# A change to a kernel

A Trainium2 kernel in Tile for eight cores. Each change is traced through the code before it is run; then its result is given, and at the end why.

## The inputs

From the reference program:

~~~python
kernel_name = 'mk_seq_preln_d2_jaxref_r8_b7c2e4'
~~~

The reference program's inputs, by name, type and shape, before any split over the cores:

~~~text
L0_attn_x: bfloat16 [8, 1024, 128]
L0_attn_Wq: bfloat16 [256, 128]
L0_attn_Wkv_down: bfloat16 [64, 128]
L0_attn_Wk_up: bfloat16 [256, 64]
L0_attn_Wv_up: bfloat16 [256, 64]
L0_attn_Wo: bfloat16 [128, 256]
L0_ffn_gate_w: bfloat16 [14, 128]
L0_ffn_w1: bfloat16 [14, 128, 256]
L0_ffn_b1: bfloat16 [14, 256]
L0_ffn_w2: bfloat16 [14, 256, 128]
L0_ffn_b2: bfloat16 [14, 128]
L1_attn_Wq: bfloat16 [128, 128]
L1_attn_Wk: bfloat16 [128, 128]
L1_attn_Wv: bfloat16 [128, 128]
L1_attn_Wo: bfloat16 [128, 128]
L1_ffn_router_w: bfloat16 [8, 128]
L1_ffn_W1: bfloat16 [8, 128, 512]
L1_ffn_b1: bfloat16 [8, 512]
L1_ffn_W2: bfloat16 [8, 512, 128]
L1_ffn_b2: bfloat16 [8, 128]
~~~

## The kernel

This version passes the check below.

~~~python
import math
from concourse import mybir, bass
import concourse.tile as tile
F32 = mybir.dt.float32
BF = mybir.dt.bfloat16
U32 = mybir.dt.uint32
I32 = mybir.dt.int32
F16 = mybir.dt.float16
AF = mybir.ActivationFunctionType
ALU = mybir.AluOpType
AX = mybir.AxisListType
ET = mybir.EngineType
SIZES = (2, 2, 2, 1, 1)
NG = len(SIZES)
TM = max(SIZES)
GM = 128 * TM
MAIN = (("A", 0), ("A", 1), ("M", 0), ("A", 2), ("M", 1), ("A", 3), ("A", 4), ("M", 2), ("M", 3), ("M", 4))
CAP = 1280
FLAG_CAP = CAP
FLAG_OK = 65536
CSH = 0.5
def input_shard_spec():
    return {"L0_attn_x": (("core_a", "core_b", "hbm"), None, None)}
class K:
    pass
def kernel(tc, ins, outs):
    nc = tc.nc
    with (
        tc.tile_pool(name="wt", bufs=1) as wt,
        tc.tile_pool(name="sb", bufs=2) as sb,
        tc.tile_pool(name="big", bufs=3, space=bass.MemoryType.PSUM) as pbig,
        tc.tile_pool(name="pod", bufs=1, space=bass.MemoryType.PSUM) as pod,
        tc.tile_pool(name="pacc", bufs=1, space=bass.MemoryType.PSUM) as pacc,
        tc.tile_pool(name="pmisc", bufs=3, space=bass.MemoryType.PSUM) as pmisc,
        tc.tile_pool(name="dr", bufs=2, space=bass.MemoryType.DRAM) as dr,
    ):
        body(tc, nc, ins, outs, wt, sb, pbig, pod, pacc, pmisc, dr)
class Pace:
    def __init__(self):
        self.free = dict(a=0.0, p=0.0, d=0.0)
        self.live = []
    def add(self, gen, at=None, bias=0.0, overlap=False):
        e = K()
        e.gen, e.bias, e.overlap = gen, bias, overlap
        e.ready = self.now() if at is None else at
        self.live.append(e)
        return e
    def now(self):
        return self.free["a"]
    def step(self):
        e = min(self.live, key=lambda x: x.ready - x.bias)
        c = next(e.gen, None)
        if c is None:
            self.live.remove(e)
            return e
        act, pe, dve, lat = c
        t = e.ready
        start = t
        for r, d in (("p", pe), ("d", dve), ("a", act)):
            if d:
                start = max(t, self.free[r])
                self.free[r] = t = start + d
        e.ready = start if e.overlap else t + 0.35 + lat
        return e
def drain(*secs):
    live = list(secs)
    while live:
        live = [s for s in live if next(s, None) is not None]
def chain(*gens):
    for g in gens:
        yield from g
def body(tc, nc, ins, outs, wt, sb, pbig, pod, pacc, pmisc, dr):
    V, S, G, T, Y = nc.vector, nc.scalar, nc.gpsimd, nc.tensor, nc.sync
    def misc(shape=None, dt=F32):
        t = pmisc.tile([128, 512], F32, name="misc", tag="misc")
        return t if dt == F32 else t[:].bitcast(dt)
    x_bf = wt.tile([128, 8, 128], BF, name="x_bf")
    xin = ins["L0_attn_x"][0].rearrange("(t p) d -> p t d", p=128)
    for i in range(2):
        Y.dma_start(out=x_bf[:, 4 * i:4 * i + 4], in_=xin[:, 4 * i:4 * i + 4])
    def load(name, shape, src, q, pool=None, tag=None):
        t = (pool or wt).tile(shape, BF, name=name, **({"tag": tag} if tag else {}))
        q.dma_start(out=t[:], in_=src)
        return t
    wkd_n = load("wkd_n", [64, 128], ins["L0_attn_Wkv_down"][:, :], S)
    wku_n = load("wku_n", [128, 2, 64], ins["L0_attn_Wk_up"].rearrange("(c m) r -> m c r", m=128), S)
    wq_n = load("wq_n", [128, 2, 128], ins["L0_attn_Wq"].rearrange("(c m) d -> m c d", m=128), S)
    wvu_n = load("wvu_n", [128, 2, 64], ins["L0_attn_Wv_up"].rearrange("(c m) r -> m c r", m=128), S)
    idf = wt.tile([128, 128], F32, name="idf")
    idb = wt.tile([128, 128], BF, name="idb")
    G.memset(idf[:], 0.0)
    G.affine_select(out=idf[:], in_=idf[:], compare_op=ALU.not_equal, fill=1.0, base=0,
                    pattern=[[-1, 128]], channel_multiplier=1)
    V.tensor_copy(idb[:], idf[:])
    mhalf = wt.tile([128, 8], F32, name="mhalf")
    G.memset(mhalf[:], -0.5)
    def ln(x, n, outp, eps=1e-5):
        st = sb.tile([128, 8, 6], F32, name="stt", tag="st")
        mv = sb.tile([128, 8, 2], F32, name="mv", tag="mv")
        rs = sb.tile([128, 8], F32, name="rs", tag="rs")
        for t in range(n):
            V.bn_stats(st[:, t], x[:, t])
        for t in range(n):
            V.bn_aggr(mv[:, t], st[:, t])
        V.tensor_scalar(rs[:, :n], mv[:, :n, 1], eps, None, ALU.add)
        G.tensor_tensor(rs[:, :n], rs[:, :n], mhalf[:, :n], ALU.pow)
        for t in range(n):
            V.tensor_scalar(outp[:, t], x[:, t], mv[:, t, 0:1], rs[:, t:t + 1], ALU.subtract, ALU.mult)
    def transposed(name, srcs, kp, dst_shape, dt=BF, copy=V.tensor_copy):
        p = misc([128, 512], BF)
        off = 0
        for s_ in srcs:
            r = s_.shape[0]
            T.transpose(p[:kp, off:off + r], s_, idb[:r, :r])
            off += r
        d = wt.tile(dst_shape, dt, name=name)
        copy(d[:], p[:kp, :off])
        return d
    xn = sb.tile([128, 8, 128], BF, name="xn", tag="D", bufs=1)
    xnT = sb.tile([128, 1024], BF, name="xnT", tag="C", bufs=1)
    qT = wt.tile([128, 2, 1024], BF, name="qT")
    kT = wt.tile([128, 2, 1024], BF, name="kT")
    latT = sb.tile([64, 1024], BF, name="latT", tag="at")
    v33 = wt.tile([128, 8, 8, 33], BF, name="v33")
    rall = wt.tile([128, 8, 8], F32, name="rall")
    qms = [wt.tile([128, 8, GM], BF, name="qm%d" % i) for i in range(2)]
    G.memset(qms[0][:], 0.0)
    def qmask(g, eng):
        s = st[g]
        s.qm = qms[g % 2]
        for j in range(4):
            r = slice(32 * j, 32 * j + 32)
            eng.tensor_copy(s.qm[r].rearrange("p (c j) n -> p c j n", c=2)[:, :, j, :s.n], qT[r, :, s.q0:s.q0 + s.n])
    st = []
    for g in range(NG):
        s = K()
        s.g, s.tg, s.t0 = g, SIZES[g], sum(SIZES[:g])
        s.n, s.q0, s.tail, s.late = 128 * s.tg, 128 * s.t0, g >= 2, g >= 3
        s.posted = s.lin_state = s.lin_done = s.routed = False
        s.x3 = wt.tile([128, s.tg, 128], F32, name="x3_%d" % g)
        s.n3b = wt.tile([128, s.tg, 128], BF, name="n3b_%d" % g)
        s.lg = wt.tile([128, s.tg, 8], F32, name="lg8_%d" % g)
        s.oh1 = wt.tile([128, s.tg, 8], BF, name="oh1_%d" % g)
        s.ob = wt.tile([128, s.tg, 128], BF, name="ob%d" % g)
        s.ev = wt.tile([128, 8, s.n], BF, name="ev%d" % g)
        st.append(s)
    for hf in range(2):
        ln(x_bf[:, 4 * hf:4 * hf + 4], 4, xn[:, 4 * hf:4 * hf + 4])
        if hf == 0:
            wkdT = transposed("wkdT", [wkd_n[:]], 128, [128, 64], copy=S.copy)
            wkuT = transposed("wkuT", [wku_n[:, 0], wku_n[:, 1]], 64, [64, 256], copy=S.copy)
            wqT = transposed("wqT", [wq_n[:, 0], wq_n[:, 1]], 128, [128, 256], copy=S.copy)
            wvuT = transposed("wvuT", [wvu_n[:, 0], wvu_n[:, 1]], 64, [64, 256], copy=S.copy)
    G.memset(v33[:, :, :, 32:33], 1.0)
    G.memset(qms[1][:], 0.0)
    for hf in range(2):
        cs = slice(512 * hf, 512 * hf + 512)
        p = misc([128, 512], BF)
        for t in range(4):
            T.transpose(p[:, t * 128:(t + 1) * 128], xn[:, 4 * hf + t], idb[:])
        V.tensor_copy(xnT[:, cs], p[:, :512])
        p = misc([128, 512])
        T.matmul(p[:64, :], wkdT[:], xnT[:, cs], start=True, stop=True)
        S.copy(latT[:, cs], p[:64, :])
        for c in range(2):
            p = misc([128, 512])
            T.matmul(p[:], wqT[:, c * 128:(c + 1) * 128], xnT[:, cs], start=True, stop=True)
            S.copy(qT[:, c, cs], p[:])
            p = misc([128, 512])
            T.matmul(p[:], wkuT[:, c * 128:(c + 1) * 128], latT[:, cs], start=True, stop=True)
            V.tensor_copy(kT[:, c, cs], p[:])
        if hf == 0:
            qmask(0, V)
    def vproj(tp):
        p = misc([128, 512])
        for u in range(2):
            t = 2 * tp + u
            T.matmul(p[:, u * 256:(u + 1) * 256], latT[:, t * 128:(t + 1) * 128], wvuT[:], start=True, stop=True)
        V.tensor_copy(v33[:, 2 * tp:2 * tp + 2, :, :32], p[:].rearrange("p (u h m) -> p u h m", u=2, m=32))
    w1_n = wt.tile([128, 14, 256], BF, name="w1_n")
    V.tensor_copy(w1_n[0:1, 0, 0:1], xn[0:1, 0, 0:1])
    Y.dma_start(out=w1_n[:], in_=ins["L0_ffn_w1"].rearrange("e d f -> d e f"))
    b1_n = sb.tile([128, 4096], BF, name="b1_n", tag="wb0")
    G.memset(b1_n[:], 0.0)
    Y.dma_start(out=b1_n[0:1, :3584], in_=ins["L0_ffn_b1"].rearrange("e f -> (e f)").unsqueeze(0))
    wo_n = load("wo_n", [128, 256], ins["L0_attn_Wo"][:, :], Y)
    gw_n = load("gw_n", [14, 128], ins["L0_ffn_gate_w"][:, :], Y)
    w2_n = load("w2_n", [128, 14, 2, 128], ins["L0_ffn_w2"].rearrange("e (c f) d -> f e c d", f=128), Y)
    b2_n = load("b2_n", [14, 128], ins["L0_ffn_b2"][:, :], Y)
    lw_n = {}
    for nm in ("Wq", "Wk", "Wv", "Wo"):
        lw_n[nm] = load("l" + nm, [128, 128], ins["L1_attn_" + nm][:, :], Y)
    rw_n = load("rw_n", [8, 128], ins["L1_ffn_router_w"][:, :], Y)
    W1_n = load("W1_n", [128, 8, 512], ins["L1_ffn_W1"].rearrange("e d f -> d e f"), Y)
    B1_n = sb.tile([128, 4096], BF, name="B1_n", tag="wb0")
    G.memset(B1_n[:], 0.0)
    Y.dma_start(out=B1_n[0:1, :], in_=ins["L1_ffn_b1"].rearrange("e f -> (e f)").unsqueeze(0))
    W2_n = load("W2_n", [128, 8, 4, 128], ins["L1_ffn_W2"].rearrange("e (c f) d -> f e c d", f=128), Y)
    B2_n = load("B2_n", [8, 128], ins["L1_ffn_b2"][:, :], Y)
    B2z = wt.tile([128, 1024], BF, name="B2z")
    G.memset(B2z[:], 0.0)
    Y.dma_start(out=B2z[0:1, :], in_=ins["L1_ffn_b2"].rearrange("e d -> (e d)").unsqueeze(0))
    tri = wt.tile([128, 128], BF, name="tri")
    G.memset(tri[:], 1.0)
    G.affine_select(out=tri[:], in_=tri[:], compare_op=ALU.is_ge, fill=0.0, base=0,
                    pattern=[[1, 128]], channel_multiplier=-1)
    negc = wt.tile([128, 128], BF, name="negc")
    G.memset(negc[:], -1.0 / 128.0)
    posc = wt.tile([128, 128], BF, name="posc")
    G.memset(posc[:], 1.0 / (128.0 * CSH))
    mone = wt.tile([128, 8], F32, name="mone")
    G.memset(mone[:], -1.0)
    ebase = wt.tile([128, 32], F32, name="ebase")
    G.memset(ebase[:], math.e)
    iota = wt.tile([128, 16], F32, name="iota")
    G.iota(iota[:], pattern=[[1, 16]], base=0, channel_multiplier=0, allow_small_or_imprecise_dtypes=True)
    bd9 = wt.tile([128, 16, 9], F32, name="bd9")
    G.memset(bd9[:], 1.0)
    G.affine_select(out=bd9[:], in_=bd9[:], compare_op=ALU.is_ge, fill=0.0, base=0,
                    pattern=[[-8, 16], [0, 9]], channel_multiplier=1)
    G.affine_select(out=bd9[:], in_=bd9[:], compare_op=ALU.is_ge, fill=0.0, base=7,
                    pattern=[[8, 16], [0, 9]], channel_multiplier=-1)
    rvar = wt.tile([128, 4], F32, name="rvar")
    V.tensor_reduce(rvar[:], bd9[:, :, 0].rearrange("p (r j) -> p j r", j=4), AX.X, ALU.add)
    io_f = sb.tile([128, 1024], F32, name="io_f", tag="at")
    G.iota(io_f[:], pattern=[[1, 1024]], base=0, channel_multiplier=0, allow_small_or_imprecise_dtypes=True)
    slots = wt.tile([128, 1024], F16, name="slots")
    G.tensor_copy(slots[:], io_f[:])
    iop = wt.tile([128, 8], F32, name="iop")
    G.iota(iop[:], pattern=[[128, 8]], base=0, channel_multiplier=1, allow_small_or_imprecise_dtypes=True)
    ioe = wt.tile([128, 8], F32, name="ioe")
    G.iota(ioe[:], pattern=[[128, 8]], base=0, channel_multiplier=0, allow_small_or_imprecise_dtypes=True)
    tris = wt.tile([128, 128], BF, name="tris")
    G.memset(tris[:], 1.0)
    G.affine_select(out=tris[:], in_=tris[:], compare_op=ALU.is_gt, fill=0.0, base=0,
                    pattern=[[1, 128]], channel_multiplier=-1)
    ones = wt.tile([128, 128], BF, name="ones")
    G.memset(ones[:], 1.0)
    lstate0 = wt.tile([128, 16, 9], F32, name="lstate")
    lst = [lstate0]
    G.memset(lstate0[:], 0.0)
    W = K()
    def late_weights():
        for tp in range(1, 4):
            vproj(tp)
            yield (0, .5, .6, 0)
        W.woT = transposed("woT", [wo_n[:, 0:128], wo_n[:, 128:256]], 128, [128, 256])
        yield (0, .25, .35, 0)
        W.gT = transposed("gT", [gw_n[:]], 128, [128, 14], F32)
        yield (0, .25, .35, 0)
        W.w1 = w1_n
        yield from absorb(w1_n, b1_n, 3584)
    def late_weights2():
        W.lqT = transposed("lqT", [lw_n["Wq"][:]], 128, [128, 128])
        W.lkT = transposed("lkT", [lw_n["Wk"][:]], 128, [128, 128])
        yield (0, .25, .35, 0)
        W.lkvT = transposed("lkvT", [lw_n["Wk"][:], lw_n["Wv"][:]], 128, [128, 256])
        yield (0, .25, .35, 0)
        W.loT = transposed("loT", [lw_n["Wo"][:]], 128, [128, 128])
        W.rT = transposed("rT", [rw_n[:]], 128, [128, 8], F32)
        yield (0, .25, .35, 0)
        W.W1 = W1_n
        yield from absorb(W1_n, B1_n, 4096)
    def absorb(src, brow, ne):
        sf = src[:].rearrange("p e f -> p (e f)")
        for o in range(0, ne, 512):
            p = misc([128, 512])
            T.matmul(p[:], negc[:], sf[:, o:o + 512], start=True, stop=False)
            T.matmul(p[:], posc[:], brow[:, o:o + 512], start=False, stop=True)
            V.tensor_tensor(sf[:, o:o + 512], sf[:, o:o + 512], p[:], ALU.add)
            yield (0, .55, .6, 0)
    scale = 32 ** -0.5
    def wide(s):
        return pbig.tile([128, 512], F32, name="wide", tag="big") if s.late else misc()
    def ecopy(s, out, in_):
        (S.copy if s.tail else V.tensor_copy)(out, in_)
    def attention(g):
        s = st[g]
        tg, n = s.tg, s.n
        s.an = sb.tile([128, TM, 8, 32], BF, name="an", tag="an")
        S.preload_act_table_set("exp_and_others")
        hs = 8 // tg
        hh_ = hs // 2
        state = K()
        def pv(c, kt, hf, P):
            if kt == 0 and hf == 0:
                state.od = pod.tile([128, 8, 33], F32, name="od", tag="od")
            od = state.od[:].rearrange("p (t h) m -> p t h m", t=tg)
            for u in range(hh_):
                h = hf * hh_ + u
                for t in range(tg):
                    T.matmul(od[:, t, h], P[:, u, t * 128:(t + 1) * 128], v33[:, kt, hs * c + h],
                             start=(kt == 0 and h == 0 and t == 0), stop=kt == 7, skip_group_check=True)
            if kt == 7 and hf == 1:
                r = rall[:, (s.t0 + c) if tg == 2 else s.t0].rearrange("p (t h) -> p t h", t=tg)
                V.reciprocal(r, od[:, :, :, 32])
                V.tensor_tensor(s.an[:, :tg, hs * c:hs * c + hs], od[:, :, :, :32],
                                r.unsqueeze(3).to_broadcast([128, tg, hs, 32]), ALU.mult)
        q = []
        for c in range(tg):
            for kt in range(8):
                for hf in range(2):
                    sp = pbig.tile([128, hh_, n], F32, name="sp", tag="big")
                    h0 = hs * c + hf * hh_
                    T.matmul(sp[:], kT[:, h0 // 4, kt * 128:(kt + 1) * 128], s.qm[:, h0:h0 + hh_, :n], start=True, stop=True)
                    P = sb.tile([128, hh_, n], BF, name="P", tag="P", bufs=6)
                    S.activation(P[:], sp[:], AF.Exp, scale=scale)
                    q.append((c, kt, hf, P))
                    if len(q) > 3:
                        pv(*q.pop(0))
                    yield (.49, .36, .03, 0)
                if c == tg - 1 and kt == 1 and g + 1 < NG:
                    qmask(g + 1, G)
        for a in q:
            pv(*a)
    def routing(lg, n):
        mx = sb.tile([128, TM, 8], F32, name="mx", tag="mx")
        ix = sb.tile([128, TM, 8], U32, name="ix", tag="ix")
        for t in range(n):
            V.max(mx[:, t], lg[:, t])
        for t in range(n):
            V.max_index(ix[:, t], mx[:, t], lg[:, t])
        return mx, ix
    def logits(s, n, gT, E, res, lg=None):
        tg = s.tg
        p = misc()
        for t in range(tg):
            T.transpose(p[:, t * 128:(t + 1) * 128], n[:, t], idf[:])
        nT = sb.tile([128, GM], F32, name="nT", tag="nT")
        ecopy(s, nT[:, :s.n], p[:, :s.n])
        res.nT = nT
        yield (0, .15 * tg, .17 * tg, 0)
        p = misc()
        for t in range(tg):
            T.matmul(p[:, t * E:(t + 1) * E], nT[:, t * 128:(t + 1) * 128], gT[:], start=True, stop=True)
        if lg is None:
            lg = sb.tile([128, TM, E], F32, name="lg", tag="lg%d" % E)
        V.tensor_copy(lg[:, :tg], p[:, :tg * E].rearrange("p (t e) -> p t e", e=E))
        res.lg = lg
        yield (0, .05, .1, 0)
    def post(g):
        s = st[g]
        tg, n = s.tg, s.n
        p = misc(dt=BF)
        for t in range(tg):
            for c in range(2):
                T.transpose(p[:, (c * tg + t) * 128:(c * tg + t + 1) * 128],
                            s.an[:, t, 4 * c:4 * c + 4].rearrange("p h m -> p (h m)"), idb[:])
        aT = sb.tile([128, 2, GM], BF, name="aT", tag="aT")
        V.tensor_copy(aT[:, :, :n], p[:, :2 * n].rearrange("p (c n) -> p c n", c=2))
        yield (0, .15 * tg, .2 * tg, 0)
        p = misc()
        for t in range(tg):
            for c in range(2):
                T.matmul(p[:, t * 128:(t + 1) * 128], aT[:, c, t * 128:(t + 1) * 128],
                         W.woT[:, c * 128:(c + 1) * 128], start=c == 0, stop=c == 1)
        s.x1 = sb.tile([128, TM, 128], F32, name="x1", tag="x1", bufs=3)
        V.tensor_tensor(s.x1[:, :tg], p[:, :n].rearrange("p (t d) -> p t d", d=128), x_bf[:, s.t0:s.t0 + tg], ALU.add)
        yield (0, .15 * tg, .2 * tg, 0)
        s.n1 = sb.tile([128, TM, 128], F32, name="nrm", tag="nrm", bufs=4)
        ln(s.x1, tg, s.n1)
        yield (0, 0, .55 * tg + .1, 1.0)
        r = K()
        yield from logits(s, s.n1, W.gT, 14, r)
        s.n1c = sb.tile([128, GM], BF, name="nTc", tag="nTc", bufs=3)
        V.tensor_scalar(s.n1c[:, :n], r.nT[:, :n], CSH, None, ALU.add)
        mx, ix = routing(r.lg, tg)
        ex = sb.tile([128, TM, 15], F32, name="ex", tag="ex")
        exx = ex[:, :tg]
        V.tensor_tensor(exx[:, :, :14], r.lg[:, :tg], mx[:, :tg, 0:1].to_broadcast([128, tg, 14]), ALU.subtract)
        V.tensor_tensor(exx[:, :, 14:15], mx[:, :tg, 1:2], mx[:, :tg, 0:1], ALU.subtract)
        S.activation(exx, exx, AF.Tanh, scale=0.5)
        oh = sb.tile([128, 2, TM, 14], F32, name="oh", tag="oh")
        for k in range(2):
            V.tensor_tensor(oh[:, k, :tg], iota[:, None, :14].to_broadcast([128, tg, 14]),
                            ix[:, :tg, k:k + 1].to_broadcast([128, tg, 14]), ALU.is_equal)
        yield (.1, 0, .15 * tg + .4, 0)
        z = sb.tile([128, TM, 4], F32, name="z", tag="z")
        zz = z[:, :tg]
        dn = sb.tile([128, TM, 15], F32, name="dn", tag="dn")
        V.tensor_scalar(dn[:, :tg], exx, -1.0, 1.0, ALU.mult, ALU.add)
        V.reciprocal(dn[:, :tg], dn[:, :tg])
        V.scalar_tensor_tensor(exx, exx, 1.0, dn[:, :tg], ALU.add, ALU.mult)
        yield (0, 0, .6, 0)
        V.tensor_reduce(zz[:, :, 1], exx[:, :, :14], AX.X, ALU.add)
        V.tensor_scalar(zz[:, :, 2:3], exx[:, :, 14:15], 1.0, None, ALU.add)
        V.scalar_tensor_tensor(zz[:, :, 2:3], zz[:, :, 1:2], 1e-10, zz[:, :, 2:3], ALU.mult, ALU.max)
        V.reciprocal(zz[:, :, 2], zz[:, :, 2])
        V.tensor_tensor(zz[:, :, 3:4], zz[:, :, 2:3], exx[:, :, 14:15], ALU.mult)
        for k in range(2):
            V.tensor_tensor(oh[:, k, :tg], oh[:, k, :tg], zz[:, :, 2 + k:3 + k].to_broadcast([128, tg, 14]), ALU.mult)
        ws = sb.tile([128, TM, 14], BF, name="ws", tag="ws")
        V.tensor_tensor(ws[:, :tg], oh[:, 0, :tg], oh[:, 1, :tg], ALU.add)
        yield (0, 0, .8, .2)
        p = misc(dt=BF)
        for t in range(tg):
            T.transpose(p[:14, t * 128:(t + 1) * 128], ws[:, t], idb[:])
        s.wT = sb.tile([14, GM], BF, name="wT", tag="wT", bufs=3)
        V.tensor_copy(s.wT[:, :n], p[:14, :n])
        d = dr.tile([14, n], BF, name="dw", tag="dw%d" % g)
        Y.dma_start(out=d[:], in_=s.wT[:, :n])
        wb = sb.tile([128, 16 * GM], BF, name="wb", tag="wb0")
        s.posted = True
        s.wb = wb[:, :14 * n].rearrange("p (e n) -> p e n", n=n)
        Y.dma_start(out=wb[:, :14 * n], in_=d[:].rearrange("e n -> (e n)").partition_broadcast(128))
        yield (0, .1, .2, 0)
    def moe0(g):
        s = st[g]
        tg, n = s.tg, s.n
        acc = pod.tile([128, 512], F32, name="acc", tag="od")
        for t in range(tg):
            T.matmul(acc[:, t * 128:(t + 1) * 128], s.wT[:, t * 128:(t + 1) * 128], b2_n[:],
                     start=t == 0, stop=False, skip_group_check=True)
        def second(e0, ne, hw):
            for e in range(ne):
                for c in range(2):
                    for t in range(tg):
                        T.matmul(acc[:, t * 128:(t + 1) * 128], hw[:, e, c, t * 128:(t + 1) * 128],
                                 w2_n[:, e0 + e, c], start=False, stop=(e0 + e == 13 and c == 1),
                                 skip_group_check=True)
        q = []
        ne = 2 // tg
        for i, e0 in enumerate(range(0, 14, ne)):
            hp = pbig.tile([128, ne, 2, n], F32, name="hp", tag="big")
            for e in range(ne):
                for c in range(2):
                    T.matmul(hp[:, e, c], W.w1[:, e0 + e, c * 128:(c + 1) * 128], s.n1c[:, :n], start=True, stop=True)
            hh = sb.tile([128, ne, 2, n], BF, name="hh", tag="hh", bufs=5)
            S.activation(hh[:], hp[:], AF.Gelu)
            hw = sb.tile([128, ne, 2, n], BF, name="hw", tag="hw", bufs=5)
            V.tensor_tensor(
                hw[:], hh[:], s.wb[:, e0:e0 + ne].unsqueeze(2).to_broadcast([128, ne, 2, n]), ALU.mult)
            q.append((e0, ne, hw))
            if len(q) > 3:
                second(*q.pop(0))
            yield (.49, .6, .25, 0)
        for a in q:
            second(*a)
        t1 = sb.tile([128, TM, 128], F32, name="t1", tag="t1")
        tt = t1[:, :tg]
        V.tensor_tensor(tt, acc[:, :n].rearrange("p (t d) -> p t d", d=128), s.n1[:, :tg], ALU.add)
        V.tensor_scalar(tt, tt, 100.0, -100.0, ALU.min, ALU.max)
        s.x2 = sb.tile([128, TM, 128], F32, name="x2", tag="x2", bufs=3)
        V.tensor_tensor(s.x2[:, :tg], tt, s.x1[:, :tg], ALU.add)
    def linattn(g):
        s = st[g]
        while g and not st[g - 1].lin_state:
            yield (0, 0, 0, .3)
        tg, n = s.tg, s.n
        lastg = g == NG - 1
        n2 = sb.tile([128, TM, 128], BF, name="n2", tag="n2")
        ln(s.x2, tg, n2)
        yield (0, 0, .55 * tg + .1, 1.0)
        p = misc(dt=BF)
        for t in range(tg):
            T.transpose(p[:, t * 128:(t + 1) * 128], n2[:, t], idb[:])
        n2T = sb.tile([128, GM], BF, name="n2T", tag="n2T")
        ecopy(s, n2T[:, :n], p[:, :n])
        yield (0, .15, .2, 0)
        p = misc()
        T.matmul(p[:, :n], W.lqT[:], n2T[:, :n], start=True, stop=True)
        T.matmul(p[:, n:2 * n], W.lkT[:], n2T[:, :n], start=True, stop=True)
        qk_ = sb.tile([128, 2 * GM], BF, name="qk", tag="qk")
        V.tensor_scalar(qk_[:, :2 * n], p[:, :2 * n], 0.0, 1e-6, ALU.max, ALU.add)
        qk = qk_[:, :2 * n].rearrange("p (a n) -> p a n", a=2)
        qv = sb.tile([128, TM, 4, 128], BF, name="qv", tag="qv")
        for j in range(4):
            V.tensor_scalar(qv[:, :tg, j], qk[:, 0].rearrange("p (t n) -> p t n", n=128), rvar[:, j:j + 1], None, ALU.mult)
        yield (0, .5, .5 * tg + .4, 0)
        p = misc()
        for t in range(tg):
            T.matmul(p[:, t * 256:(t + 1) * 256], n2T[:, t * 128:(t + 1) * 128], W.lkvT[:], start=True, stop=True)
        pk = p[:, :256 * tg].rearrange("p (t k) -> p t k", t=tg)
        kn = sb.tile([128, TM, 128], BF, name="kn", tag="kn")
        V.tensor_scalar(kn[:, :tg], pk[:, :, 0:128], 0.0, 1e-6, ALU.max, ALU.add)
        vn = sb.tile([128, TM, 16, 9], BF, name="vn", tag="vn")
        G.memset(vn[:, :, :, 8:9], 1.0)
        ecopy(s, vn[:, :tg, :, :8], pk[:, :, 128:256].rearrange("p t (h m) -> p t h m", m=8))
        yield (0, .3, .33 * tg, 0)
        p = misc()
        kvb = []
        for t in range(tg):
            if not (lastg and t == tg - 1):
                T.matmul(p[:, t * 144:(t + 1) * 144], kn[:, t], vn[:, t].rearrange("p h m -> p (h m)"), start=True, stop=True)
        for t in range(tg):
            kvb.append(None)
            if g or t:
                kvb[t] = sb.tile([128, 16, 9], BF, name="kvb", tag="kvb", bufs=4)
                G.tensor_tensor(kvb[t][:], lst[0][:], bd9[:], ALU.mult)
            if not (lastg and t == tg - 1):
                new = sb.tile([128, 16, 9], F32, name="lst", tag="lst", bufs=3)
                V.tensor_tensor(new[:].rearrange("p h m -> p (h m)"), lst[0][:].rearrange("p h m -> p (h m)"),
                                p[:, t * 144:(t + 1) * 144], ALU.add)
                lst[0] = new
        s.lin_state = True
        yield (0, .1, .25 * tg, .3)
        while g and not st[g - 1].lin_done:
            yield (0, 0, 0, .3)
        op = pacc.tile([128, TM, 16, 9], F32, name="lop", tag="acc")
        for t in range(tg):
            ts_ = slice(t * 128, (t + 1) * 128)
            at = sb.tile([128, 4, 4, 128], BF, name="at", tag="at")
            for r in range(4):
                sp = wide(s)
                T.matmul(sp[:], qk[32 * r:32 * r + 32, 1, ts_],
                         qv[32 * r:32 * r + 32, t].rearrange("p j n -> p (j n)"), start=True, stop=True)
                spv = sp[:].rearrange("p (j n) -> p j n", n=128)
                tri4 = tri[:, None, :].to_broadcast([128, 4, 128])
                if s.tail and r % 2:
                    raw = sb.tile([128, 4, 128], BF, name="raw", tag="raw")
                    S.copy(raw[:], spv)
                    G.tensor_tensor(at[:, r], raw[:], tri4, ALU.mult)
                else:
                    V.tensor_tensor(at[:, r], spv, tri4, ALU.mult)
                if r % 2:
                    yield (0, .5, 1.2, 0)
            if kvb[t] is not None:
                T.matmul(op[:, t].rearrange("p h m -> p (h m)"), qk[:, 0, ts_], kvb[t][:].rearrange("p h m -> p (h m)"),
                         start=t == 0, stop=False, skip_group_check=True)
            for h in range(16):
                T.matmul(op[:, t, h], at[:, h // 4, h % 4], vn[:, t, h],
                         start=kvb[t] is None and t == 0 and h == 0, stop=True, skip_group_check=True)
        yield (0, .5, .05, 0)
        dd = sb.tile([128, TM, 16], F32, name="dd", tag="dd")
        V.tensor_scalar(dd[:, :tg], op[:, :tg, :, 8], 1e-6, None, ALU.add)
        V.reciprocal(dd[:, :tg], dd[:, :tg])
        on = sb.tile([128, TM, 16, 8], BF, name="on", tag="on")
        V.tensor_tensor(on[:, :tg], op[:, :tg, :, :8], dd[:, :tg].unsqueeze(3).to_broadcast([128, tg, 16, 8]), ALU.mult)
        s.lin_done = True
        yield (0, 0, .8, 0)
        p = misc(dt=BF)
        for t in range(tg):
            T.transpose(p[:, t * 128:(t + 1) * 128], on[:, t].rearrange("p h m -> p (h m)"), idb[:])
        oT = sb.tile([128, GM], BF, name="oT", tag="oT")
        ecopy(s, oT[:, :n], p[:, :n])
        yield (0, .1, .2, 0)
        p = misc()
        for t in range(tg):
            T.matmul(p[:, t * 128:(t + 1) * 128], oT[:, t * 128:(t + 1) * 128], W.loT[:], start=True, stop=True)
        V.tensor_tensor(s.x3[:, :tg], p[:, :n].rearrange("p (t d) -> p t d", d=128), s.x2[:, :tg], ALU.add)
        yield (0, .1, .3, 0)
    def route1(g):
        s = st[g]
        tg = s.tg
        n3 = sb.tile([128, TM, 128], F32, name="nrm", tag="nrm", bufs=4)
        ln(s.x3, tg, n3)
        V.tensor_scalar(s.n3b[:, :tg], n3[:, :tg], CSH, None, ALU.add)
        yield (0, 0, .55 * tg + .1, 1.0)
        r = K()
        yield from logits(s, n3, W.rT, 8, r, s.lg)
        mx, ix = routing(r.lg, tg)
        V.tensor_tensor(s.oh1[:, :tg], iota[:, None, :8].to_broadcast([128, tg, 8]),
                        ix[:, :tg, 0:1].to_broadcast([128, tg, 8]), ALU.is_equal)
        s.routed = True
        yield (0, 0, .15 * tg + .1, 0)
    def ffn(g):
        s = st[g]
        tg, n = s.tg, s.n
        ohb = s.oh1
        diag = sb.tile([128, TM, 8, 128], BF, name="diag", tag="D", bufs=1)
        for t in range(tg):
            V.tensor_tensor(diag[:, t], idb[:, None, :].to_broadcast([128, 8, 128]),
                                               ohb[:, t].unsqueeze(2).to_broadcast([128, 8, 128]), ALU.mult)
        p = misc(dt=BF)
        for t in range(tg):
            T.transpose(p[:8, t * 128:(t + 1) * 128], ohb[:, t], idb[:])
        mT = sb.tile([8, GM], BF, name="mT", tag="mT", bufs=3)
        ecopy(s, mT[:, :n], p[:8, :n])
        yield (0, .1, 1.2 * tg + .2, 0)
        xm = sb.tile([128, 8, TM, 128], BF, name="xmd", tag="C", bufs=1)
        for t in range(tg):
            for eg in range(2):
                p = wide(s)
                T.matmul(p[:], s.n3b[:, t], diag[:, t, 4 * eg:4 * eg + 4], start=True, stop=True)
                ecopy(s, xm[:, 4 * eg:4 * eg + 4, t], p[:].rearrange("p (e n) -> p e n", e=4))
            yield (1.0 if s.tail else 0, .55, 0 if s.tail else 1.2, 0)
        hr = sb.tile([128, 4, GM], BF, name="hrd", tag="hrd", bufs=1)
        for hf in range(2):
            hp = wide(s)
            for e in range(8):
                for c in range(2):
                    o = (2 * hf + c) * 128
                    T.matmul(hp[:, c * n:(c + 1) * n], W.W1[:, e, o:o + 128], xm[:, e, :tg],
                             start=e == 0 and c == 0, stop=e == 7, skip_group_check=True)
            src = hp[:, :2 * n].rearrange("p (c n) -> p c n", c=2)
            if s.tail:
                S.activation(hr[:, 2 * hf:2 * hf + 2, :n], src, AF.Relu)
            else:
                V.tensor_scalar(hr[:, 2 * hf:2 * hf + 2, :n], src, 0.0, None, ALU.max)
            yield (.6 if s.tail else 0, 1.1 * tg, 0 if s.tail else .6, 0)
        ob = s.ob
        ye = sb.tile([128, TM, 8, 128], BF, name="ye", tag="wb0")
        for t in range(tg):
            for eg in range(2):
                p = wide(s)
                for c in range(4):
                    T.matmul(p[:], hr[:, c, t * 128:(t + 1) * 128], W2_n[:, 4 * eg:4 * eg + 4, c],
                             start=c == 0, stop=c == 3)
                ecopy(s, ye[:, t, 4 * eg:4 * eg + 4], p[:].rearrange("p (e n) -> p e n", e=4))
            yield (1.0 if s.tail else 0, 2.2, 0 if s.tail else 1.2, 0)
        acc = misc()
        for t in range(tg):
            av = acc[:, t * 128:(t + 1) * 128]
            T.matmul(av, mT[:, t * 128:(t + 1) * 128], B2_n[:], start=t == 0, stop=False, skip_group_check=True)
            for e in range(8):
                T.matmul(av, diag[:, t, e], ye[:, t, e], start=False, stop=e == 7, skip_group_check=True)
        V.tensor_tensor(ob[:], acc[:, :n].rearrange("p (t d) -> p t d", d=128), s.x3[:, :tg], ALU.add)
        send(g)
        yield (0, 1.0, .4, 0)
    def ffn_half(hf):
        tiles = [(s, t) for s in st for t in range(s.tg) if (s.t0 + t) // 4 == hf]
        gs = [s for s in st if s.t0 // 4 == hf]
        while not all(s.routed for s in gs):
            yield (0, 0, 0, .4)
        late = hf == 1
        k = [0]
        def evac(out, in_, relu=False):
            k[0] += 1
            if k[0] % 3:
                S.activation(out, in_, AF.Relu if relu else AF.Copy)
            elif relu:
                V.tensor_scalar(out, in_, 0.0, None, ALU.max)
            else:
                V.tensor_copy(out, in_)
        def bank():
            return pbig.tile([128, 512], F32, name="wide", tag="big") if late else misc()
        ev_c = (.33, 0, .2, 0)
        def cost(pe, n):
            return (ev_c[0] * n, pe, ev_c[2] * n, 0)
        p = misc()
        for i, (s, t) in enumerate(tiles):
            for j in range(i):
                T.matmul(p[:, 8 * i:8 * i + 8], ones[:], tiles[j][0].oh1[:, tiles[j][1]],
                         start=False, stop=False, skip_group_check=True)
            T.matmul(p[:, 8 * i:8 * i + 8], tris[:], s.oh1[:, t], start=i == 0, stop=True, skip_group_check=True)
        sl = sb.tile([128, 4, 8], F32, name="sl", tag="sl")
        V.tensor_tensor(sl[:], p[:, :32].rearrange("p (t e) -> p t e", e=8), ioe[:, None, :].to_broadcast([128, 4, 8]), ALU.add)
        for s in gs:
            o = s.t0 - 4 * hf
            V.tensor_tensor(sl[:, o:o + s.tg], sl[:, o:o + s.tg], s.oh1[:], ALU.mult)
        slot = sb.tile([128, 4], F32, name="slot", tag="slot")
        V.tensor_reduce(slot[:], sl[:], AX.X, ALU.add)
        yield (0, .3, .6, 0)
        D = sb.tile([128, 4, 1024], BF, name="D", tag="D", bufs=1)
        for i in range(4):
            V.tensor_scalar(D[:, i], slots[:], slot[:, i:i + 1], None, ALU.is_equal)
        p = misc()
        for i in range(4):
            T.matmul(p[:, i * 128:(i + 1) * 128], slot[:, i:i + 1].to_broadcast([128, 128]), idf[:], start=True, stop=True)
        srow = sb.tile([128, 512], F16, name="srow", tag="srow", bufs=1)
        evac(srow[:], p[:])
        yield (.5, .9, 1.6, 0)
        xg = sb.tile([128, 1024], BF, name="xg", tag="xg", bufs=1)
        for eg in range(2):
            p = bank()
            for i, (s, t) in enumerate(tiles):
                T.matmul(p[:], s.n3b[:, t], D[:, i, 512 * eg:512 * eg + 512], start=i == 0, stop=i == 3)
            evac(xg[:, 512 * eg:512 * eg + 512], p[:])
            yield cost(1.0, 1)
        C = sb.tile([128, 8, 512], BF, name="C", tag="C", bufs=1)
        Y_ = sb.tile([128, 8, 128], BF, name="Y_", tag="Y_", bufs=1)
        hrs = {}
        def second(eg):
            p = bank()
            T.matmul(p[:], ones[:], B2z[:, 512 * eg:512 * eg + 512], start=True, stop=False, skip_group_check=True)
            for e in range(4 * eg, 4 * eg + 4):
                for c in range(4):
                    T.matmul(p[:, (e % 4) * 128:(e % 4 + 1) * 128], hrs[e][:, c], W2_n[:, e, c], start=False, stop=c == 3,
                             skip_group_check=True)
            evac(Y_[:, 4 * eg:4 * eg + 4], p[:].rearrange("p (e d) -> p e d", e=4))
        for e in range(8):
            p = bank()
            for c in range(4):
                T.matmul(p[:, c * 128:(c + 1) * 128], W.W1[:, e, c * 128:(c + 1) * 128], xg[:, e * 128:(e + 1) * 128],
                         start=True, stop=True)
            hrs[e] = sb.tile([128, 4, 128], BF, name="hr", tag="hr", bufs=6)
            evac(hrs[e][:].rearrange("p c n -> p (c n)"), p[:], True)
            V.tensor_scalar(C[:, e], srow[:], iop[:, e:e + 1], None, ALU.is_equal)
            yield cost(.35, 1)
            if e == 5:
                second(0)
                yield cost(1.3, 1)
        second(1)
        yield cost(1.3, 1)
        for s in gs:
            acc = misc()
            for t in range(s.tg):
                i = s.t0 + t - 4 * hf
                for e in range(8):
                    T.matmul(acc[:, t * 128:(t + 1) * 128], C[:, e, i * 128:(i + 1) * 128], Y_[:, e], start=e == 0, stop=e == 7)
            V.tensor_tensor(s.ob[:], acc[:, :s.n].rearrange("p (t d) -> p t d", d=128), s.x3[:], ALU.add)
            send(s.g)
            yield (0, .6 * s.tg, .2 * s.tg, 0)
    def send(g):
        s = st[g]
        ev = s.ev
        with tc.collective(replica_groups=[list(range(8))], shared_outs=[ev[:]], sems=1) as cc:
            (recv,) = cc.sems
            inc = cc.remote_dma_broadcast_einops(ev[:], s.ob[:].rearrange("p t d -> p (t d)"), remote_sem=recv,
                                                 repeat="R p f -> S p R f")
            cc.wait_inc(recv, inc, acquire=[ev[:]])
        o = outs[0].rearrange("b (t p) d -> p b t d", p=128)
        for b in range(8):
            Y.dma_start(out=o[:, b, s.t0:s.t0 + s.tg], in_=ev[:, b].rearrange("p (t d) -> p t d", d=128))
    fi = wt.tile([128, 2], I32, name="fi")
    def flags():
        while not all(s.routed for s in st):
            yield (0, 0, 0, .5)
        rf = rall[:].rearrange("p a b -> p (a b)")
        ok = sb.tile([128, 64], F32, name="ok", tag="ok", bufs=1)
        V.tensor_scalar(ok[:], rf, 1e-30, None, ALU.is_ge)
        V.scalar_tensor_tensor(ok[:], rf, 1e25, ok[:], ALU.is_le, ALU.mult)
        okc = sb.tile([128, 2], F32, name="okc", tag="okc", bufs=1)
        V.tensor_reduce(okc[:, 0:1], ok[:], AX.X, ALU.add)
        okb = sb.tile([128, 2], BF, name="okb", tag="okb", bufs=1)
        V.tensor_copy(okb[:, 0:1], okc[:, 0:1])
        p = misc()
        for s in st:
            for t in range(s.tg):
                i = s.t0 + t
                T.matmul(p[:, 8 * (i // 4):8 * (i // 4) + 8], ones[:], s.oh1[:, t], start=i == 0, stop=i % 4 == 3,
                         skip_group_check=True)
        T.matmul(p[:, 16:17], ones[:], okb[:, 0:1], start=False, stop=True, skip_group_check=True)
        mine = wt.tile([128, 16], F32, name="fl_mine")
        G.memset(mine[:, 10:], 0.0)
        cnt = sb.tile([128, 17], F32, name="cnt", tag="cnt", bufs=1)
        V.tensor_copy(cnt[:], p[:, :17])
        V.tensor_tensor(mine[:, 0:8], cnt[:, 0:8], cnt[:, 8:16], ALU.add)
        V.tensor_copy(mine[:, 8:9], cnt[:, 16:17])
        V.tensor_reduce(mine[:, 9:10], cnt[:, 0:16], AX.X, ALU.max)
        V.tensor_scalar(mine[:, 9:10], mine[:, 9:10], 128.5, None, ALU.is_ge)
        every = wt.tile([128, 8, 16], F32, name="fl_every")
        with tc.collective(replica_groups=[list(range(8))], shared_outs=[every[:]], sems=1) as cc:
            (recv,) = cc.sems
            inc = cc.remote_dma_broadcast_einops(every[:], mine[:], remote_sem=recv, repeat="R p f -> S p R f")
            cc.wait_inc(recv, inc, acquire=[every[:]])
        yield (0, 0, .5, 0)
        tot = sb.tile([128, 16], F32, name="tot", tag="tot", bufs=1)
        V.tensor_reduce(tot[:, :10], every[:, :, :10].rearrange("p r e -> p e r"), AX.X, ALU.add)
        fl = sb.tile([128, 4], F32, name="fl", tag="fl", bufs=1)
        V.tensor_reduce(fl[:, 0:1], tot[:, :8], AX.X, ALU.max)
        V.tensor_scalar(fl[:, 0:1], fl[:, 0:1], FLAG_CAP + 0.5, None, ALU.is_ge)
        V.tensor_scalar(fl[:, 1:2], tot[:, 8:9], FLAG_OK - 0.5, None, ALU.is_le)
        V.tensor_tensor(fl[:, 0:1], fl[:, 0:1], fl[:, 1:2], ALU.max)
        V.tensor_tensor(fl[:, 0:1], fl[:, 0:1], tot[:, 9:10], ALU.max)
        V.tensor_scalar(fl[:, 0:1], fl[:, 0:1], 0.5, None, ALU.is_ge)
        V.tensor_copy(fi[:], fl[:, 0:2])
        yield (0, 0, .5, 0)
    def safe_attention(g):
        s = st[g]
        qmask(g, G)
        s.an = sb.tile([128, TM, 8, 32], BF, name="an", tag="an")
        for t in range(s.tg):
            od = pod.tile([128, 8, 33], F32, name="sod", tag="od")
            for h in range(8):
                sps = []
                mm = sb.tile([128, 2], F32, name="mm", tag="mm")
                for u in range(2):
                    sp = pbig.tile([128, 512], F32, name="ssp", tag="big")
                    T.matmul(sp[:], s.qm[:, h, t * 128:(t + 1) * 128], kT[:, h // 4, u * 512:(u + 1) * 512],
                             start=True, stop=True)
                    V.tensor_reduce(mm[:, u:u + 1], sp[:], AX.X, ALU.max)
                    sps.append(sp)
                nb = sb.tile([128, 1], F32, name="nb", tag="nb")
                V.tensor_reduce(nb[:], mm[:], AX.X, ALU.max)
                V.tensor_scalar(nb[:], nb[:], -scale, None, ALU.mult)
                P = sb.tile([128, 8, 128], BF, name="sP", tag="xg", bufs=1)
                for u in range(2):
                    S.activation(P[:, 4 * u:4 * u + 4], sps[u][:].rearrange("p (k n) -> p k n", k=4), AF.Exp,
                                 bias=nb[:], scale=scale)
                pT = misc(dt=BF)
                for kt in range(8):
                    T.transpose(pT[:, kt * 128:(kt + 1) * 128], P[:, kt], idb[:])
                PT = sb.tile([128, 1024], BF, name="sPT", tag="Y_", bufs=1)
                V.tensor_copy(PT[:], pT)
                for kt in range(8):
                    T.matmul(od[:, h], PT[:, kt * 128:(kt + 1) * 128], v33[:, kt, h],
                             start=(h == 0 and kt == 0), stop=kt == 7, skip_group_check=True)
            r = sb.tile([128, 8], F32, name="sr", tag="sr")
            V.reciprocal(r[:], od[:, :, 32])
            V.tensor_tensor(s.an[:, t], od[:, :, :32], r[:].unsqueeze(2).to_broadcast([128, 8, 32]), ALU.mult)
    def recompute():
        lst[0] = lstate0
        for g in range(NG):
            st[g].lin_state = st[g].lin_done = False
        for g in range(NG):
            safe_attention(g)
            drain(post(g))
            drain(moe0(g))
            drain(linattn(g))
            drain(route1(g))
    def capacity():
        a = sb.tile([128, 8, 8], F32, name="ca", tag="ca", bufs=1)
        for s in st:
            for t in range(s.tg):
                c = s.t0 + t
                m = sb.tile([128, 4], F32, name="cm", tag="cm")
                V.tensor_reduce(m[:, 0:1], s.lg[:, t], AX.X, ALU.max)
                e = sb.tile([128, 8], F32, name="ce", tag="ce")
                V.tensor_scalar(e[:], s.lg[:, t], m[:, 0:1], None, ALU.subtract)
                S.activation(e[:], e[:], AF.Exp)
                V.tensor_reduce(m[:, 1:2], e[:], AX.X, ALU.add)
                V.reciprocal(m[:, 1:2], m[:, 1:2])
                V.tensor_scalar(a[:, c], s.oh1[:, t], m[:, 1:2], None, ALU.mult)
        every = sb.tile([128, 8, 64], F32, name="cev", tag="at")
        room = sb.tile([128, 16 * GM], BF, name="croom", tag="wb0")[:].bitcast(F32)
        room2 = sb.tile([128, 16 * GM], BF, name="croom2", tag="wb0")[:].bitcast(F32)
        with tc.collective(replica_groups=[list(range(8))], shared_outs=[every[:]], sems=1) as cc:
            (recv,) = cc.sems
            inc = cc.remote_dma_broadcast_einops(every[:], a[:].rearrange("p t e -> p (t e)"), remote_sem=recv,
                                                 repeat="R p f -> S p R f")
            cc.wait_inc(recv, inc, acquire=[every[:]])
        A = every[:].rearrange("p r (t e) -> p (r t) e", e=8)
        def count(th, kp):
            V.tensor_tensor(kp, A, th[:, None, :].to_broadcast([128, 64, 8]), ALU.is_ge)
            c = sb.tile([128, 8], F32, name="cc", tag="cc")
            V.tensor_reduce(c[:], kp.rearrange("p a e -> p e a"), AX.X, ALU.add)
            cb = sb.tile([128, 8], BF, name="ccb", tag="ccb")
            V.tensor_copy(cb[:], c[:])
            p = misc()
            T.matmul(p[:, :8], ones[:], cb[:], start=True, stop=True)
            return p
        lo = sb.tile([128, 8], F32, name="clo", tag="clo", bufs=1)
        hi = sb.tile([128, 8], F32, name="chi", tag="chi", bufs=1)
        V.memset(lo[:], 0.0)
        V.memset(hi[:], 2.0)
        keep = room[:, 0:512].rearrange("p (a e) -> p a e", e=8)
        for _ in range(30):
            mid = sb.tile([128, 8], F32, name="cmid", tag="cmid")
            V.tensor_tensor(mid[:], lo[:], hi[:], ALU.add)
            V.tensor_scalar(mid[:], mid[:], 0.5, None, ALU.mult)
            p = count(mid, keep)
            d = sb.tile([128, 2, 8], F32, name="cd", tag="cd")
            over = sb.tile([128, 8], F32, name="cov", tag="cov")
            V.tensor_scalar(over[:], p[:, :8], CAP + 0.5, None, ALU.is_ge)
            V.tensor_tensor(d[:, 0], mid[:], lo[:], ALU.subtract)
            V.tensor_tensor(d[:, 0], d[:, 0], over[:], ALU.mult)
            V.tensor_tensor(d[:, 1], hi[:], mid[:], ALU.subtract)
            V.tensor_tensor(d[:, 1], d[:, 1], over[:], ALU.mult)
            V.tensor_tensor(lo[:], lo[:], d[:, 0], ALU.add)
            V.tensor_tensor(hi[:], mid[:], d[:, 1], ALU.add)
        p = count(hi, keep)
        need = sb.tile([128, 8], F32, name="cne", tag="cne", bufs=1)
        V.tensor_scalar(need[:], p[:, :8], -1.0, float(CAP), ALU.mult, ALU.add)
        tie = room[:, 512:1024].rearrange("p (a e) -> p a e", e=8)
        V.tensor_tensor(tie, A, lo[:, None, :].to_broadcast([128, 64, 8]), ALU.is_ge)
        pos = room[:, 1024:1536].rearrange("p (a e) -> p a e", e=8)
        V.tensor_scalar(pos, A, 0.0, None, ALU.is_gt)
        V.tensor_tensor(tie, tie, pos, ALU.mult)
        V.tensor_tensor(tie, tie, keep, ALU.subtract)
        tb = sb.tile([128, 64, 8], BF, name="ctb", tag="xg", bufs=1)
        V.tensor_copy(tb[:], tie)
        within = misc()
        T.matmul(within[:], tri[:], tb[:].rearrange("p a e -> p (a e)"), start=True, stop=True)
        total = misc()
        T.matmul(total[:], ones[:], tb[:].rearrange("p a e -> p (a e)"), start=True, stop=True)
        V.tensor_copy(pos, total[:].rearrange("p (a e) -> p a e", e=8))
        run = room2[:, 0:520].rearrange("p (a e) -> p a e", e=8)
        V.memset(run[:, 0], 0.0)
        for i in range(64):
            V.tensor_tensor(run[:, i + 1], run[:, i], pos[:, i], ALU.add)
        V.tensor_tensor(pos, within[:].rearrange("p (a e) -> p a e", e=8), run[:, :64], ALU.add)
        V.tensor_tensor(pos, pos, need[:, None, :].to_broadcast([128, 64, 8]), ALU.is_le)
        V.tensor_tensor(pos, pos, tie, ALU.mult)
        V.tensor_tensor(keep, keep, pos, ALU.add)
        pid = V.partition_id()
        kept = sb.tile([128, 8, 8], F32, name="ckl", tag="ckl", bufs=1)
        V.tensor_copy(kept[:], keep[:, bass.ds(pid * 8, 8)])
        lost = sb.tile([128, 8], F32, name="clst", tag="clst", bufs=1)
        V.tensor_reduce(lost[:], kept[:], AX.X, ALU.add)
        V.tensor_scalar(lost[:], lost[:], -1.0, 1.0, ALU.mult, ALU.add)
        V.tensor_tensor(kept[:, :, 0], kept[:, :, 0], lost[:], ALU.add)
        for s in st:
            V.tensor_copy(s.oh1[:], kept[:, s.t0:s.t0 + s.tg])
    def tailchain(g):
        ends = [h for h in range(2) if st[g].t0 + st[g].tg == 4 * h + 4]
        return chain(linattn(g), route1(g), *([flags()] if g == NG - 1 else []), *[ffn_half(h) for h in ends])
    with tc.manual_schedule(engines={ET.Activation}):
        vproj(0)
        pace = Pace()
        pace.add(chain(late_weights(), late_weights2()))
        for kind, g in MAIN:
            s = st[g]
            while kind == "M" and not s.posted:
                pace.step()
            e = pace.add((attention if kind == "A" else moe0)(g), bias=.5, overlap=True)
            e.ready = max(e.ready, pace.now())
            while pace.step() is not e or e in pace.live:
                pass
            pace.free["d"] += .6
            pace.add(post(g) if kind == "A" else tailchain(g), at=pace.now() + 1.5)
        while pace.live:
            pace.step()
    soft = nc.values_load(fi[0:1, 1:2], min_val=0, max_val=1)
    rare = nc.values_load(fi[0:1, 0:1], min_val=0, max_val=1)
    with tc.If(rare != 0):
        with tc.If(soft != 0):
            recompute()
        capacity()
        for g in range(NG):
            drain(ffn(g))
~~~

## The check

Each version is built for the chip and then run in the instruction-level simulator with its race detector on. The run must end, and the outputs must be finite and agree with the reference within bounds. A version can fail by a data race, a semaphore race, a deadlock, NaN or inf, wrong values, a read of memory that it has not written, or a refusal by the build. The simulator fills memory that was never written with NaN and refuses most reads of bytes that still belong to an earlier tile. Tile gives a tile its slot at its first write; tiles of one tag take their slots in the order in which the code first writes them, while other ready work may be reordered; a deadlock over slots is found when the kernel is built.

## Change 1, to the kernel above

~~~diff
--- before.py
+++ after.py
@@ -883,7 +883,7 @@
             s = st[g]
             while kind == "M" and not s.posted:
                 pace.step()
-            e = pace.add((attention if kind == "A" else moe0)(g), bias=.5, overlap=True)
+            e = pace.add((attention if kind == "A" else moe0)(g), bias=4.0, overlap=True)
             e.ready = max(e.ready, pace.now())
             while pace.step() is not e or e in pace.live:
                 pass
~~~

### Trace

1. The diff has one hunk. The `bias` of each main generator (`attention`, `moe0`) in `Pace` goes from .5 to 4.0. No shape, tag, bank or semaphore is edited. `step` picks the minimum of `ready - bias`, so the order in which `late_weights`, `late_weights2`, `post` and `tailchain` are emitted moves against the main work.

2. First trips. `late_weights` has ready 0 and attention(0) has ready 0, key -4. Body 0 costs (.49,.36,.03): PE to .36, DVE to .39, ACT starts at .39, so ready is .39. Later bodies add .49, giving .39+.49k. After body 7 ready is 3.82, key -.18; body 8 also runs, reaching 4.31. Only then is the first late step taken. Nine attention bodies precede `vproj(1)`.

3. Does any `pv` reach ahead of it? `if len(q) > 3: pv(*q.pop(0))` makes body i pop item i-3. Body 7 pops item 4: c=0, kt=2, hf=0, which reads `v33[:, 2, h]`. `vproj(0)` wrote kt 0 and 1; `vproj(1)` writes `v33[:, 2:4, :, :32]`; the memset covers only column 32. Under bias .5, body 1 ends with key .38, so `vproj(1)` comes after two bodies. Under 4.0 the read is traced before the write, and the dependency becomes write-after-read. This is an unwritten read on every schedule, if the kernel builds. `vproj(2)` (after body 18, needed at body 11) is late too.

4. Are Python names missing? `woT` is emitted in A1 near 20.9, before post(0)'s second step near 28. `gT` comes near 26, before logits. `W.w1` is set near 31. After A1 the loop on `s.posted` has no main entry, so absorb chunks 2 to 7 run between post(0)'s steps, chunk 7 just before post(0)'s last step. `lqT` comes within M0, before tailchain(0). These names close; w1 is also complete for M0.

5. Tag `wb0` has two slots, written in the order `b1_n`, `B1_n`, wb(0), wb(1). Wb(0) takes b1_n's slot, whose last reader is w1 chunk 7, already emitted. Wb(1) needs a further release. `B1_n` is read by all eight W1 chunks, `posc[:], brow[:, o:o + 512]`; wb(0) is read by moe0(0). In first-write order wb(0) holds the slot freed by `b1_n`; could wb(1) take wb(0)'s own slot again once moe0(0) ends, leaving `B1_n` resident?

6. With a free pool it could, so step 5 alone is not a cycle. The tag's third post-load tile, wb(1), gets whichever slot is freed first. moe0(0) depends on w1 and wb(0), neither of which needs W1 chunks. Its products end without `B1_n`, so wb(0)'s slot may serve wb(1). If slots rotate strictly, wb(1) waits for W1 chunk 8.

7. When is chunk 8 emitted? A late step needs main ready to exceed late ready by 4, about one step per 5 to 6 units. W1 chunk 1 falls near 65, chunk 2 near 71, chunk 3 near 77 as M1 starts, chunk 8 near 107, within A4. M1 ends near 89. Under rotation, M1's `hw` waits for wb(1), Gelu 6 waits on `hh` (bufs=5), and the Activation order is fixed by `manual_schedule`. post(2)'s `ecopy` is `S.copy`, behind those Gelus; its second logits `misc` tile, near 103, precedes chunk 8's `misc`. tail1's transpose near 102 likewise needs moe0(1). First writes of `misc` keep code order, so chunk 8 could not start: a closed cycle. This depends on rotation, which the printed lines do not settle.

8. Correction to the weight of step 6: a scheduler that allocates from released slots takes wb(0)'s slot, because moe0(0)'s accessors are free of the cycle. The cycle is therefore possible, not certain. The absorb writes to `W1_n` precede `ffn_half`'s reads only if late work has finished; the first half waits for groups 0 and 1 to be routed, well after 107.

9. PSUM tags and banks: pools and shapes are unchanged, and bank dependencies follow the traced order. The early `pv` multiplies P by never-written columns of `v33`; PE sums them into `od`, and NaN would follow in `an`. The unwritten read is met before any NaN output.

10. Ranking: the read of `v33[:, 2]` before `vproj(1)` is certain on every schedule and occurs in the first attention group. The slot cycle over `B1_n` would be found earlier, at the build, but is only possible. The forecast is a read of never-written memory.

Verdict before the run: it reads memory that it has not written, or goes out of bounds (chance of passing: 2 in 100).

### Result

The version read memory that it had not written, or went out of bounds.

~~~text
concourse.bass_interp.WorkerFailure: Worker process crashed during simulation: 1 (exit code 1), 2 (exit code 1), 3 (exit code 1), 4 (exit code 1), 5 (exit code 1), 6 (exit code 1), 7 (exit code 1), 8 (exit code 1)
Worker 1 raised RuntimeError: Attempt to read data for sbuf tensor v33_139 (id: 19) accessed memory that's partially uninitialized
(The other workers' errors are in this exception's `raised`, and on stderr.)
~~~

## Trying a fix

Step 3 found it: worker 1's unwritten `v33_139` is `v33`, read at kt 2 before `vproj(1)`. A repair must restore the late weights' turn against the main work. Biasing them 3.5 keeps the old gap of .5 and also serves `B1_n`; hoisting `vproj` would not.

~~~diff
--- before.py
+++ after.py
@@ -879,5 +879,5 @@
         vproj(0)
         pace = Pace()
-        pace.add(chain(late_weights(), late_weights2()))
+        pace.add(chain(late_weights(), late_weights2()), bias=3.5)
         for kind, g in MAIN:
             s = st[g]
~~~

Until attention(0) ends only two generators are live, so their order is the passing kernel's and every `v33` write precedes its read. The absorb chunks also keep pace with the main work, so `B1_n` is freed early. What remains of the change is that `post` and `tailchain` lag by 3.5 more. Their tiles of `an`, `nrm`, `x1` and `nT` could outlive a slot and close a cycle with the fixed Activation order; the counts suggest not. Chance of passing: 85 in 100.

The patched version passed the check.

The run confirms that the `v33` reads now find written data and that the slots held at the build; it was not run on a chip. The patch cures the fault. It gives up the added lead of the main work over the late weights, keeps it over `post` and `tailchain`, and puts the late weights 3.5 ahead of those. The order still rests on cost numbers. The try's "must restore the late weights' turn" is too strong: hoisting the three remaining `vproj` calls would also put every `v33` write before its read, and change 1 met no slot deadlock over `B1_n` that a repair had to serve. Hoisting was not tested. The message names no instruction, so "read at kt 2" is likely, not shown.

## Why change 1 failed

Dependencies follow the traced order, so a write that is emitted after a read cannot supply it; it becomes a write that waits for the read. Before the change, the bias of .5 let `vproj(1)` in after two bodies, and nothing else protected these lines.

A chip would be harmed (not run): the numerators would use leftover SBUF bytes. The denominator in column 32 stays sound, so `rall` and the range test that `flags` makes on it would not notice.

The trace in hindsight. The forecast was right, by the real cause. Step 3, on the schedule of step 2, decided it, and both hold when recounted.

Step 6 is false in "the tag's third post-load tile, wb(1)": after `b1_n` and `B1_n`, wb(1) is the second.

Step 7's cycle rested on a guess about slot rotation. The result settles that doubt for this version: it was built and simulated, so no slot deadlock was found. The patched version built and ran too, so it has no such cycle.

To carry over. When a priority or bias in a generator-based emitter changes, recompute the emission order and check that each producer step is emitted before the first consumer body that reads its slice, since no name or flag here ties `attention` to `vproj`.
